# A change to a kernel

A Trainium2 kernel in raw Bass. Each change is traced through the code before it is run; then its result is given, and at the end why.

## The inputs

The reference program's inputs, by name, type and shape:

~~~text
x: float32 [32, 32, 512]
itok_B_0_23: int32 [32]
itok_B_0_2: int32 [32]
L0_cond_W: float32 [512, 512]
L0_cond_b: float32 [512]
L0_cond_lora_As: float32 [32, 512, 16]
L0_cond_lora_Bs: float32 [32, 16, 512]
L0_attn_Wq: float32 [512, 512]
L0_attn_Wk: float32 [512, 128]
L0_attn_Wv: float32 [512, 128]
L0_attn_Wo: float32 [512, 512]
L0_attn_cos: float32 [512, 16]
L0_attn_sin: float32 [512, 16]
L0_cond2_W: float32 [512, 512]
L0_cond2_lora_A: float32 [5, 512, 32]
L0_cond2_lora_B_w: float32 [512, 32]
L0_ffn_router_w: float32 [4, 512]
L0_ffn_A: float32 [4, 16, 512]
L0_ffn_B: float32 [4, 512, 16]
~~~

## The kernel

This version passes the check below. Parts that the changes do not touch are left out, as marked.

~~~python
from contextlib import ExitStack
import numpy as np
import concourse.bass as bass
from concourse import mybir
F32 = mybir.dt.float32
F32R = mybir.dt.float32r
I32 = mybir.dt.int32
ALU = mybir.AluOpType
ACT = mybir.ActivationFunctionType
AX = mybir.AxisListType
P = 128
B, T, D = 32, 32, 512
KT = D // P
G = 4
SEQ = B // G
TOK = SEQ * T
TT = TOK // P
HD, NG, PH = 16, 8, 4
R1, R2 = 16, 32
SLOTS, LABELS = 32, 5
E, R = 4, 16
EW = E * R + E
PAIRS = SEQ // 2
NEG = -3.0e38
STEPS = 9
POOL_SLOTS = 4
C_ID, C_SEL, C_CAUSAL, C_KG, C_SLOT, C_LABEL, C_TRI, C_SIGN, C_N = 0, 128, 384, 416, 420, 428, 432, 464, 465
M_CS, M_BIAS, M_SMALL = 0, 2 * T, 2 * T + KT
M_N = M_SMALL + C_N - C_CAUSAL
W_RAT, W_BW, W_A2T, W_BT, W_N = 0, KT * EW, KT * EW + KT * P, KT * EW + KT * P + 2 * D, KT * EW + KT * P + 3 * D
def rope_rows():
    p = np.arange(P)
    return HD * (NG // 2 * (p // 64) + p % 32 // 8) + 8 * (p // 32 % 2) + p % 8
def shape_constants():
    c = np.zeros((P, C_N), np.float32)
    p = np.arange(P)
    c[:, C_ID:C_ID + P] = np.eye(P)
    c[:, C_SIGN] = np.where(rope_rows() % HD < HD // 2, -1, 1)
    c[:, C_CAUSAL:C_CAUSAL + T] = np.where(np.arange(T)[None] <= (p % T)[:, None], 0, NEG)
    c[:, C_KG:C_KG + NG // 2] = (rope_rows() // HD % (NG // 2))[:, None] == np.arange(NG // 2)
    c[:, C_SLOT:C_SLOT + SEQ] = 2.0 * ((p // R1)[:, None] == np.arange(SEQ))
    c[:, C_LABEL:C_LABEL + 4] = 0.5 * ((p // R2)[:, None] == np.arange(4))
    j_before_e = np.arange(E)[None, :] < np.arange(E)[:, None]
    c[:, C_TRI:C_TRI + 2 * E * E] = np.stack([j_before_e, ~j_before_e], 1).reshape(-1)
    for a in range(4):
        for half in range(2):
            for d in range(HD):
                c[HD * (a + 4 * half) + d, C_SEL + 64 * a + 32 * half + HD * (a % 2) + d] = 1
    return c
def program(nc, xt, xn, idt, wt, wq, wkv, wo, w2, mix_in, small_in, lA, lB, consts, out):
    ctx = ExitStack()
    with ctx:
        def sb(name, shape, dt=F32):
            return ctx.enter_context(nc.sbuf_tensor(name, shape, dt))
        def sem(name):
            return ctx.enter_context(nc.semaphore(name))
        K = sb("K", [P, C_CAUSAL])
        mix = sb("mixed", [P, M_N])
        ids = sb("ids", [1, 2, B], I32)
        Wn = sb("Wn", [P, KT, D])
        W2 = Wn
        WT = [sb(f"WT{i}", [P, KT, D], F32R) for i in "hl"]
        Wqn = sb("Wqn", [P, KT, D])
        Wq = [sb(f"Wq{i}", [P, KT, PH, P], F32R) for i in "hl"]
        Wkv = [sb(f"Wkv{i}", [P, KT, 2, P], F32R) for i in "hl"]
        Won = Wqn
        Wo = [sb(f"Wo{i}", [P, PH, D], F32R) for i in "hl"]
        BT = [sb("BTh", [P, D], F32R),
              sb("BTl", [P, D], F32R)]
        RL = sb("RL", [P, LABELS, KT, EW])
        RS = sb("RS", [P, SEQ, KT, EW])
        xF = [sb(f"xF{i}", [P, KT, TOK]) for i in range(2)]
        xT = [sb(f"xT{i}", [P, KT, TOK], F32R) for i in "hl"]
        A1 = [sb(f"A1{i}", [P, SEQ, R1, KT]) for i in range(2)]
        B1 = [sb(f"B1{i}", [P, D]) for i in range(2)]
        hT = sb("hT", [P, TOK])
        yS = [sb(f"yT{i}", [P, KT, TOK], F32R) for i in "hl"]
        qx = sb("qx", [P, PH, TOK])
        kx = sb("kx", [P, TOK])
        kv = sb("kv", [P, 2, TOK])
        qkc = sb("qkc", [P, PH + 1, TOK])
        qks = sb("qks", [P, PH + 1, TOK])
        sin2 = sb("sin2", [P, T])
        qr = sb("qr", [P, SEQ, PH, T])
        kr = sb("kr", [P, TOK])
        Kbd = sb("Kbd", [P, SEQ, NG // 2, T])
        Vbd = sb("Vbd", [P, SEQ, 2, 2 * HD])
        sm = sb("sm", [P, 2, 2 * NG, T])
        C4 = sm[:].rearrange("p i a b -> p (i a b)")[:, 0:4 * EW].rearrange("p (l n) -> p l n", l=4)
        mx = sb("mx", [P, PAIRS, 2 * NG])
        ex = sb("ex", [P, PAIRS, 2 * NG, T])
        su = sb("su", [P, PAIRS, 2 * NG])
        ri = sb("ri", [P, PAIRS, 2 * NG])
        PT = sb("PT", [P, 2, 4, P])
        RTT = PT[0:EW].rearrange("p i s n -> p (i s n)")[:, 0:D]
        cT = [sb(f"cT{i}", [P, PH, SEQ, T], F32R) for i in "hl"]
        xres = sb("xres", [P, TT, D])
        x1 = sb("x1", [P, 2, TT, D])
        early = x1[:].rearrange("p a t d -> p (a t d)")
        RAT = early[:, W_RAT:W_BW].rearrange("p (c n) -> p c n", c=KT)
        Bw4 = early[:, W_BW:W_A2T].rearrange("p (c m) -> p c m", c=KT)
        A2T = early[:, W_A2T:W_BT].rearrange("p (i k m) -> p i k m", i=2, k=KT)
        Btn = RS[:].rearrange("p s k n -> p (s k n)")[:, 0:D]
        x1T = sb("x1T", [P, TT, KT, P])
        Wkvn = x1T[:].rearrange("p t (k n) m -> p (t k) n m", n=2)
        mid = sb("mid", [P, TT, EW])
        m1 = sb("m1", [P, TT])
        lm = sb("lm", [P, TT, E])
        above = sb("above", [P, TT, E, 2, E])
        rk = sb("rk", [P, TT, E])
        le = sb("le", [P, TT, E])
        gw = sb("gw", [P, TT, E])
        gs = sb("gs", [P, TT])
        gr = sb("gr", [P, TT])
        mg = sb("mg", [P, TT, 2, E * R])
        mgT = sb("mgT", [P, TT, P], F32R)
        bank = [ctx.enter_context(nc.psum_tensor(f"bank{i}", [P, 512], F32)) for i in range(8)]
        FR, SMALL, SC, YB, ZB, XB = bank[0:2], bank[2], bank[3:5], bank[5], bank[6], bank[7]
        d_ids, d_K, d_mix, d_kv, d_o, d_w2, d_small, d_bt, d_xres, d_rs, d_slot_pool = map(
            sem, "d_ids d_K d_mix d_kv d_o d_w2 d_small d_bt d_xres d_rs d_slot_pool".split())
        d_W = [sem(f"d_W{k}") for k in range(KT)]
        d_q = [sem(f"d_q{k}") for k in range(2)]
        d_x = [[sem(f"d_x{i}{h}") for h in range(2)] for i in range(2)]
        d_out = [sem(f"d_out{i}") for i in range(2)]
        d_slot = [sem(f"d_slot{i}") for i in range(2)]
        RTT_ps, RTT_sb, C4_ps, C4_sb, RL_ps, RL_sb, BT_h, zeroed, signed = map(
            sem, "RTT_ps RTT_sb C4_ps C4_sb RL_ps RL_sb BT_h zeroed signed".split())
        WT_h, WT_l, Wq_h, Wq_l, Wkv_h, Wkv_l, Wo_h, Wo_l, BT_l, xT_h, xT_l, yT_h, yT_l, cT_l = map(
            sem, "WT_h WT_l Wq_h Wq_l Wkv_h Wkv_l Wo_h Wo_l BT_l xT_h xT_l yT_h yT_l cT_l".split())
        h_ps, h_sb, y_ps, q_ps, q_sb, kv_ps, kv_sb, kx_sb, k_sin, q_sin, k_cos, q_cos = map(
            sem, "h_ps h_sb y_ps q_ps q_sb kv_ps kv_sb kx_sb k_sin q_sin k_cos q_cos".split())
        k_rope, q_rope, kbd_sb, vs_ps, vbd_sb = map(sem, "k_rope q_rope kbd_sb vs_ps vbd_sb".split())
        sc_ps, masked, maxed, shifted, exped, summed, recip, normed, pt_ps, pt_sb, ctx_ps, ctx_sb = map(
            sem, "sc_ps masked maxed shifted exped summed recip normed pt_ps pt_sb ctx_ps ctx_sb".split())
        wo_ps, x1_sb, x1T_ps, x1T_sb, mid_ps, mid_sb = map(
            sem, "wo_ps x1_sb x1T_ps x1T_sb mid_ps mid_sb".split())
        g_step, g_exp, g_mid, mgT_ps, mgT_h, mgT_l, dl_ps, fin_sb = map(
            sem, "g_step g_exp g_mid mgT_ps mgT_h mgT_l dl_ps fin_sb".split())
        ident = K[:, C_ID:C_ID + P]
        COS, SIN = mix[:, M_CS:M_CS + T], mix[:, M_CS + T:M_CS + 2 * T]
        bias = mix[:, M_BIAS:M_BIAS + KT]
        def small(col, n):
            return mix[:, M_SMALL + col - C_CAUSAL:M_SMALL + col - C_CAUSAL + n]
        def flat(ap):
            return ap.rearrange("p a b -> p (a b)")
        def load_slots(eng, g, seqs, arrived):
            slots = [eng.value_load(ids[0:1, 0, g * SEQ + s:g * SEQ + s + 1], min_val=0, max_val=SLOTS - 1) for s in seqs]
            for s, slot in zip(seqs, slots):
                eng.dma_start(A1[g % 2][:, s].rearrange("p r k -> p (r k)"),
                              lA[bass.ds(slot, 1)].rearrange("a p n -> p (a n)")).then_inc(arrived, 16)
                eng.dma_start(B1[g % 2][R1 * s:R1 * (s + 1), :],
                              lB[bass.ds(slot, 1)].rearrange("a r o -> (a r) o")).then_inc(arrived, 16)
        block = ctx.enter_context(nc.Block())
        @block.sync
        def _(sp):
            xf = xn.rearrange("(g t s) u d -> g t (s u) d", g=G, t=TT)
            of = out.rearrange("(g t s) u d -> g t (s u) d", g=G, t=TT)
            def load_x(g):
                if g >= 2:
                    sp.wait_ge(h_ps, g - 1)
                    sp.wait_ge(xT_l, 2 * (g - 1))
                for h in range(2):
                    sp.dma_start(xF[g % 2][:, 2 * h:2 * h + 2], xt[g, :, 2 * h:2 * h + 2]).then_inc(d_x[g % 2][h], 16)
            def load_labels(g):
                if g:
                    sp.wait_ge(mid_ps, TT * g)
                else:
                    sp.wait_ge(RL_sb, KT)
                    sp.wait_ge(BT_l, 1)
                for s in range(SEQ):
                    label = sp.value_load(ids[0:1, 1, g * SEQ + s:g * SEQ + s + 1], min_val=0, max_val=LABELS - 1)
                    sp.dma_start(RS[:, s].rearrange("p k n -> p (k n)"),
                                 RL[:, bass.ds(label, 1)].rearrange("p a k n -> p (a k n)")).then_inc(d_rs, 16)
            def load_xres(g):
                if g:
                    sp.wait_ge(x1_sb, TT * g)
                for t in range(TT):
                    sp.dma_start(xres[:, t, :], xf[g, t]).then_inc(d_xres, 16)
            def next_slots(g):
                if g >= 2:
                    sp.wait_ge(h_ps, g - 1)
                    sp.wait_ge(y_ps, 2 * (g - 1))
                load_slots(sp, g, range(SEQ), d_slot[g % 2])
            def load_w(k):
                sp.dma_start(Wn[:, k], wt[k]).then_inc(d_W[k], 16)
            def load_ids():
                sp.dma_start(ids[:], idt).then_inc(d_ids, 16)
            def load_wq(i):
                sp.dma_start(Wqn[:, 2 * i:2 * i + 2], wq[:, 2 * i:2 * i + 2]).then_inc(d_q[i], 16)
            def load_constants():
                sp.dma_start(K[:], consts[:, 0:C_CAUSAL]).then_inc(d_K, 16)
            def load_mix():
                sp.dma_start(mix[:], mix_in).then_inc(d_mix, 16)
            def first_slots():
                sp.wait_ge(d_ids, 16)
                load_slots(sp, 0, range(POOL_SLOTS, SEQ), d_slot[0])
            def load_wkv():
                sp.dma_start(Wkvn, wkv).then_inc(d_kv, 16)
            def load_w2():
                sp.wait_ge(WT_l, KT)
                sp.dma_start(W2[:], w2).then_inc(d_w2, 16)
            def load_small():
                sp.dma_start(early[:, 0:W_BT], small_in[:, 0:W_BT]).then_inc(d_small, 16)
            def load_wo():
                sp.wait_ge(Wq_l, KT)
                sp.dma_start(Won[:], wo).then_inc(d_o, 16)
            def load_b():
                sp.dma_start(Btn, small_in[:, W_BT:W_N]).then_inc(d_bt, 16)
            def store_tile(g, t):
                sp.wait_ge(fin_sb, TT * g + t + 1)
                sp.dma_start(of[g, t], x1[:, g % 2, t, :]).then_inc(d_out[g % 2], 16)
            load_mix()
            load_ids()
            load_w(3)
            load_x(0)
            first_slots()
            load_small()
            load_w2()
            load_xres(0)
            load_wkv()
            load_x(1)
            load_wo()
            load_x(2)
            load_b()
            load_constants()
            next_slots(1)
            load_x(3)
            next_slots(2)
            next_slots(3)
            load_labels(0)
            load_labels(1)
            load_xres(1)
            store_tile(0, 0)
            load_xres(2)
            store_tile(0, 1)
            load_labels(2)
            store_tile(1, 0)
            load_xres(3)
            store_tile(1, 1)
            load_labels(3)
            store_tile(2, 0)
            store_tile(2, 1)
            store_tile(3, 0)
            store_tile(3, 1)
            for i in range(2):
                sp.wait_ge(d_out[i], 16 * TT * G // 2)
        @block.scalar
        def _(act):
            def load_w(k):
                act.dma_start(Wn[:, k], wt[k]).then_inc(d_W[k], 16)
            def load_wq(i):
                act.dma_start(Wqn[:, 2 * i:2 * i + 2], wq[:, 2 * i:2 * i + 2]).then_inc(d_q[i], 16)
            def copy(dst, src):
                return nc.scalar.copy(dst, src)
            def load_exp():
                act.wait_ge(zeroed, 1)
                nc.scalar.activation(gs[:], gr[:], ACT.Exp)
            def x_high(g, h):
                act.wait_ge(d_x[g % 2][h], 16 * (g // 2 + 1))
                if g:
                    act.wait_ge(y_ps, 2 * g)
                copy(flat(xT[0][:, 2 * h:2 * h + 2]), flat(xF[g % 2][:, 2 * h:2 * h + 2])).then_inc(xT_h, 1)
            def w_high(k):
                act.wait_ge(d_W[k], 16)
                copy(WT[0][:, k], Wn[:, k]).then_inc(WT_h, 1)
            def wq_high(c):
                act.wait_ge(d_q[c // 2], 16)
                copy(flat(Wq[0][:, c]), Wqn[:, c]).then_inc(Wq_h, 1)
            def wo_high(h):
                act.wait_ge(d_o, 16)
                copy(Wo[0][:, h], Won[:, h]).then_inc(Wo_h, 1)
            def y_high(g, h):
                if g == 0:
                    act.wait_ge(d_mix, 16)
                act.wait_ge(y_ps, 2 * g + h + 1)
                for c in (2 * h, 2 * h + 1):
                    nc.scalar.activation(yS[0][:, c, :], FR[h][:, (c % 2) * TOK:(c % 2 + 1) * TOK], ACT.Identity,
                                         bias=bias[:, c:c + 1]).then_inc(yT_h, 1)
            def swap(dst, src):
                for r in range(0, P, 32):
                    i = copy(dst[r:r + 32], src[r ^ 32:(r ^ 32) + 32])
                return i
            def q_swap(g, h):
                act.wait_ge(q_ps, 2 * g + h + 1)
                swap(flat(qx[:, 2 * h:2 * h + 2]), FR[h][:]).then_inc(q_sb, 1)
            def kv_copy(g):
                act.wait_ge(kv_ps, g + 1)
                copy(flat(kv[:]), SMALL[:]).then_inc(kv_sb, 1)
            def k_swap(g):
                swap(kx[:], SMALL[:, 0:TOK]).then_inc(kx_sb, 1)
            def v_copy(g):
                act.wait_ge(vs_ps, g + 1)
                copy(Vbd[:].rearrange("p s h n -> p (s h n)"), SMALL[:]).then_inc(vbd_sb, 1)
            def rtt_copy():
                act.wait_ge(RTT_ps, 1)
                copy(RTT, YB[0:EW]).then_inc(RTT_sb, 1)
            def b_high():
                act.wait_ge(d_bt, 16)
                nc.scalar.mul(BT[0][:], Btn, 4.0).then_inc(BT_h, 1)
            def rl_copy(k, src):
                act.wait_ge(RL_ps, k + 1)
                copy(RL[:, :, k], src[:, 0:LABELS * EW].rearrange("p (l n) -> p l n", l=LABELS)).then_inc(RL_sb, 1)
            def exp(g, j):
                act.wait_ge(shifted, PAIRS * g + j + 1)
                nc.scalar.activation(flat(ex[:, j]), flat(sm[:, j % 2]), ACT.Exp, scale=HD ** -0.5).then_inc(exped, 1)
            def pt_copy(g, j, src):
                act.wait_ge(pt_ps, PAIRS * g + j + 1)
                copy(flat(PT[:, j % 2]), src[:]).then_inc(pt_sb, 1)
            def ctx_high(g, r, src):
                act.wait_ge(ctx_ps, 2 * g + r + 1)
                copy(cT[0][:, :, 4 * r:4 * r + 4, :].rearrange("p h s t -> p s h t"),
                     src[:].rearrange("p (s h t) -> p s h t", s=4, h=PH)).then_inc(ctx_sb, 1)
            def x1_cols(g, t, src):
                act.wait_ge(x1T_ps, TT * g + t + 1)
                copy(flat(x1T[:, t]), src[:]).then_inc(x1T_sb, 1)
            def gate_exp(g, ts, n=0):
                act.wait_ge(g_step, STEPS * (g + n) + 4)
                nc.scalar.activation(flat(le[:, ts]), flat(lm[:, ts]), ACT.Exp).then_inc(g_exp, 1)
            def mgT_copy(g, ts, src):
                act.wait_ge(mgT_ps, TT * g + ts.stop)
                copy(mgT[:, ts], src[:, 2 * P:4 * P].rearrange("p (t n) -> p t n", t=TT)[:, ts]).then_inc(mgT_h, ts.stop - ts.start)
# ... lines 322 to 385 left out
            pt_copy(1, 1, YB)
            gate_exp(0, slice(0, TT))
            q_swap(2, 0)
            kv_copy(2)
            mgT_copy(0, slice(0, TT), XB)
            k_swap(2)
            ctx_high(1, 0, ZB)
# ... lines 393 to 405 left out
            pt_copy(2, 0, ZB)
            gate_exp(1, slice(0, TT))
            exp(2, 3)
            q_swap(3, 0)
            pt_copy(2, 1, YB)
            q_swap(3, 1)
            kv_copy(3)
            mgT_copy(1, slice(0, TT), XB)
            k_swap(3)
            ctx_high(2, 0, ZB)
# ... lines 416 to 420 left out
            exp(3, 1)
            pt_copy(3, 0, FR[0])
            x1_cols(2, 0, XB)
            x1_cols(2, 1, YB)
            exp(3, 2)
            pt_copy(3, 1, FR[1])
            exp(3, 3)
            ctx_high(3, 0, ZB)
            pt_copy(3, 2, FR[0])
            gate_exp(2, slice(0, TT))
            pt_copy(3, 3, FR[1])
            ctx_high(3, 1, SMALL)
            x1_cols(3, 0, SC[0])
            mgT_copy(2, slice(0, TT), XB)
            gate_exp(3, slice(0, 1))
            x1_cols(3, 1, SC[1])
            gate_exp(3, slice(1, 2), 1)
            mgT_copy(3, slice(0, 1), SC[0])
            mgT_copy(3, slice(1, 2), SC[1])
        @block.gpsimd
        def _(pool):
            def norm(g, j):
                pool.wait_ge(recip, PAIRS * g + j + 1)
                nc.gpsimd.tensor_tensor(ex[:, j], ex[:, j],
                                        ri[:, j, :, None].broadcast_to((P, 2 * NG, T)), ALU.mult).then_inc(normed, 1)
            def shift(g, j):
                pool.wait_ge(maxed, PAIRS * g + j + 1)
                nc.gpsimd.tensor_tensor(sm[:, j % 2], sm[:, j % 2], mx[:, j, :, None].broadcast_to((P, 2 * NG, T)),
                                        ALU.subtract).then_inc(shifted, 1)
            def k_times_cos(g):
                if g == 0:
                    pool.wait_ge(d_mix, 16)
                pool.wait_ge(kv_sb, g + 1)
                nc.gpsimd.tensor_tensor(qkc[:, PH].rearrange("p (s t) -> p s t", t=T), kv[:, 0].rearrange("p (s t) -> p s t", t=T),
                                        COS[:, None, :].broadcast_to((P, SEQ, T)), ALU.mult).then_inc(k_cos, 1)
            def k_times_sin(g):
                if g == 0:
                    pool.wait_ge(signed, 1)
                pool.wait_ge(kx_sb, g + 1)
                nc.gpsimd.tensor_tensor(qks[:, PH].rearrange("p (s t) -> p s t", t=T), kx[:].rearrange("p (s t) -> p s t", t=T),
                                        sin2[:, None, :].broadcast_to((P, SEQ, T)), ALU.mult).then_inc(k_sin, 1)
            def k_sum(g):
                pool.wait_ge(k_sin, g + 1)
                pool.wait_ge(k_cos, g + 1)
                nc.gpsimd.tensor_tensor(kr[:], qkc[:, PH], qks[:, PH], ALU.add).then_inc(k_rope, 1)
            def q_sum(g, h):
                pool.wait_ge(q_sin, 2 * g + h + 1)
                pool.wait_ge(q_cos, 2 * g + h + 1)
                s = slice(2 * h, 2 * h + 2)
                nc.gpsimd.tensor_tensor(qr[:, :, s, :].rearrange("p s h t -> p h s t"),
                                        qkc[:, s].rearrange("p h (s t) -> p h s t", t=T),
                                        qks[:, s].rearrange("p h (s t) -> p h s t", t=T), ALU.add).then_inc(q_rope, 1)
            def k_blocks(g, r):
                pool.wait_ge(k_rope, g + 1)
                nc.gpsimd.tensor_tensor(Kbd[:, 4 * r:4 * r + 4],
                                        kr[:, 4 * T * r:4 * T * (r + 1)].rearrange("p (s t) -> p s t", t=T)[:, :, None].broadcast_to((P, 4, NG // 2, T)),
                                        small(C_KG, NG // 2)[:, None, :, None].broadcast_to((P, 4, NG // 2, T)), ALU.mult).then_inc(kbd_sb, 1)
            def wkv_high():
                pool.wait_ge(d_kv, 16)
                nc.gpsimd.tensor_copy(Wkv[0][:], Wkvn).then_inc(Wkv_h, 1)
            def wkv_low():
                pool.wait_ge(Wkv_h, 1)
                nc.gpsimd.tensor_tensor(Wkv[1][:], Wkvn, Wkv[0][:].bitcast(F32), ALU.subtract).then_inc(Wkv_l, 1)
            def wo_low(h):
                pool.wait_ge(Wo_h, h + 1)
                nc.gpsimd.tensor_tensor(Wo[1][:, h], Won[:, h], Wo[0][:, h].bitcast(F32), ALU.subtract).then_inc(Wo_l, 1)
# ... lines 487 to 555 left out
        def _(dve):
            V = nc.vector
            def x_low(g, h):
                dve.wait_ge(xT_h, 2 * g + h + 1)
                V.tensor_tensor(flat(xT[1][:, 2 * h:2 * h + 2]), flat(xF[g % 2][:, 2 * h:2 * h + 2]),
                                flat(xT[0][:, 2 * h:2 * h + 2].bitcast(F32)), ALU.subtract).then_inc(xT_l, 1)
            def w_low(k):
                dve.wait_ge(WT_h, k + 1)
                V.tensor_tensor(WT[1][:, k], Wn[:, k], WT[0][:, k].bitcast(F32), ALU.subtract).then_inc(WT_l, 1)
            def y_low(g, h):
                dve.wait_ge(yT_h, KT * g + 2 * h + 2)
                for c in (2 * h, 2 * h + 1):
                    V.scalar_tensor_tensor(out=yS[1][:, c], in0=FR[h][:, (c % 2) * TOK:(c % 2 + 1) * TOK], scalar=bias[:, c:c + 1],
                                           in1=yS[0][:, c].bitcast(F32), op0=ALU.add, op1=ALU.subtract).then_inc(yT_l, 1)
            def wq_low(c):
                dve.wait_ge(Wq_h, c + 1)
                V.tensor_tensor(flat(Wq[1][:, c]), Wqn[:, c], flat(Wq[0][:, c].bitcast(F32)), ALU.subtract).then_inc(Wq_l, 1)
            def sine_sign():
                dve.wait_ge(d_mix, 16)
                V.tensor_tensor(sin2[:], SIN, small(C_SIGN, 1).broadcast_to((P, T)), ALU.mult).then_inc(signed, 1)
            def c4_blocks():
                dve.wait_ge(C4_ps, 1)
                V.tensor_tensor(C4, XB[:, None, 0:EW].broadcast_to((P, 4, EW)),
                                small(C_LABEL, 4)[:, :, None].broadcast_to((P, 4, EW)), ALU.mult).then_inc(C4_sb, 1)
            def b_low():
                dve.wait_ge(BT_h, 1)
                V.scalar_tensor_tensor(out=BT[1][:], in0=Btn, scalar=4.0, in1=BT[0][:].bitcast(F32),
                                       op0=ALU.mult, op1=ALU.subtract).then_inc(BT_l, 1)
            def ctx_low(g, r, src):
                dve.wait_ge(ctx_sb, 2 * g + r + 1)
                V.tensor_tensor(cT[1][:, :, 4 * r:4 * r + 4, :].rearrange("p h s t -> p s h t"),
                                src[:].rearrange("p (s h t) -> p s h t", s=4, h=PH),
                                cT[0][:, :, 4 * r:4 * r + 4, :].bitcast(F32).rearrange("p h s t -> p s h t"),
                                ALU.subtract).then_inc(cT_l, 1)
            def adapter_mask(g):
                if g == 0:
                    dve.wait_ge(d_mix, 16)
                dve.wait_ge(h_ps, g + 1)
                V.tensor_tensor(hT[:].rearrange("p (q e t) -> p q e t", e=2, t=T),
                                SMALL[:, 0:2 * T].rearrange("p (e t) -> p e t", e=2)[:, None].broadcast_to((P, SEQ // 2, 2, T)),
                                small(C_SLOT, SEQ).rearrange("p (q e) -> p q e", e=2)[:, :, :, None].broadcast_to((P, SEQ // 2, 2, T)),
                                ALU.mult).then_inc(h_sb, 1)
            def mask(g, j):
                dve.wait_ge(sc_ps, PAIRS * g + j + 1)
                if g or j >= 2:
                    dve.wait_ge(exped, PAIRS * g + j - 1)
                V.tensor_tensor(sm[:, j % 2], SC[j % 2][:].rearrange("p (a s) -> p a s", s=T),
                                small(C_CAUSAL, T)[:, None].broadcast_to((P, 2 * NG, T)), ALU.add).then_inc(masked, 1)
            def top(g, j):
                dve.wait_ge(masked, PAIRS * g + j + 1)
                V.tensor_reduce(mx[:, j], sm[:, j % 2], AX.X, ALU.max).then_inc(maxed, 1)
            def sums(g, j):
                dve.wait_ge(exped, PAIRS * g + j + 1)
                V.tensor_reduce(su[:, j], ex[:, j], AX.X, ALU.add).then_inc(summed, 1)
                dve.wait_ge(summed, PAIRS * g + j + 1)
                V.reciprocal(ri[:, j], su[:, j]).then_inc(recip, 1)
            def q_cosine(g, h):
                s = slice(2 * h, 2 * h + 2)
                dve.wait_ge(q_sb, 2 * g + h + 1)
                if g:
                    dve.wait_ge(q_rope, 2 * g)
                V.tensor_tensor(qkc[:, s].rearrange("p h (s t) -> p (h s) t", t=T), FR[h][:].rearrange("p (a t) -> p a t", t=T),
                                COS[:, None, :].broadcast_to((P, 2 * SEQ, T)), ALU.mult).then_inc(q_cos, 1)
            def q_sine(g, h):
                s = slice(2 * h, 2 * h + 2)
                dve.wait_ge(q_sb, 2 * g + h + 1)
                if g:
                    dve.wait_ge(q_rope, 2 * g)
                else:
                    dve.wait_ge(signed, 1)
                V.tensor_tensor(qks[:, s].rearrange("p h (s t) -> p (h s) t", t=T), qx[:, s].rearrange("p h (s t) -> p (h s) t", t=T),
                                sin2[:, None, :].broadcast_to((P, 2 * SEQ, T)), ALU.mult).then_inc(q_sin, 1)
            def residual(g, t, src):
                dve.wait_ge(wo_ps, TT * g + t + 1)
                dve.wait_ge(d_xres, 16 * (TT * g + TT))
                if g >= 2:
                    dve.wait_ge(d_out[g % 2], 16 * TT * (g // 2))
                V.tensor_tensor(x1[:, g % 2, t], src[:], xres[:, t], ALU.add).then_inc(x1_sb, 1)
            def gate_step(ins):
                ins.then_inc(g_step, 1)
# ... lines 636 to 652 left out
            def gate_weigh(g, ts, n=0):
                dve.wait_ge(g_step, STEPS * (g + n) + 6)
                dve.wait_ge(g_exp, g + n + 1)
                gate_step(V.scalar_tensor_tensor(out=gw[:, ts], in0=rk[:, ts], scalar=1.5, in1=le[:, ts],
                                                 op0=ALU.is_lt, op1=ALU.mult))
                dve.wait_ge(g_step, STEPS * (g + n) + 7)
                gate_step(V.tensor_reduce(gs[:, ts], gw[:, ts], AX.X, ALU.add))
                dve.wait_ge(g_step, STEPS * (g + n) + 8)
                gate_step(V.reciprocal(gr[:, ts], gs[:, ts]))
            def gate_rows(g, t, n=0):
                dve.wait_ge(g_step, STEPS * (g + n) + 9)
                for i in range(2):
                    V.scalar_tensor_tensor(out=mg[:, t, i].rearrange("p (e r) -> p e r", e=E),
                                           in0=mid[:, t, 0:E * R].rearrange("p (e r) -> p e r", e=E), scalar=gr[:, t:t + 1],
                                           in1=gw[:, t, :, None].broadcast_to((P, E, R)), op0=ALU.mult,
                                           op1=ALU.mult).then_inc(g_mid, 1)
            def mgT_low(g, ts, src):
                dve.wait_ge(mgT_h, TT * g + ts.stop)
                V.tensor_tensor(mgT[E * R:P, ts], src[E * R:P, 2 * P:4 * P].rearrange("p (t n) -> p t n", t=TT)[:, ts],
                                mgT[E * R:P, ts].bitcast(F32), ALU.subtract).then_inc(mgT_l, ts.stop - ts.start)
            def finish(g, t, src):
                dve.wait_ge(dl_ps, TT * g + t + 1)
                V.tensor_tensor(x1[:, g % 2, t], src[:], x1[:, g % 2, t], ALU.add).then_inc(fin_sb, 1)
# ... lines 676 to 725 left out
            adapter_mask(2)
            top(1, 1)
            residual(0, 0, XB)
            y_low(2, 0)
            mask(1, 2)
            y_low(2, 1)
            mask(1, 3)
            top(1, 2)
            residual(0, 1, YB)
            x_low(3, 0)
            sums(1, 1)
            gate_rank(0, slice(0, TT), XB)
            gate_weigh(0, slice(0, TT))
            gate_rows(0, 0)
            gate_rows(0, 1)
            top(1, 3)
            sums(1, 2)
            q_cosine(2, 0)
            mgT_low(0, slice(0, TT), XB)
            q_sine(2, 0)
            x_low(3, 1)
            ctx_low(1, 0, ZB)
            sums(1, 3)
            finish(0, 0, XB)
            finish(0, 1, YB)
            q_cosine(2, 1)
            q_sine(2, 1)
            mask(2, 0)
            top(2, 0)
            ctx_low(1, 1, ZB)
            sums(2, 0)
            mask(2, 1)
            top(2, 1)
            residual(1, 0, XB)
            adapter_mask(3)
            mask(2, 2)
            mask(2, 3)
            sums(2, 1)
            top(2, 2)
            top(2, 3)
            residual(1, 1, YB)
            y_low(3, 0)
            y_low(3, 1)
            sums(2, 2)
            gate_rank(1, slice(0, TT), XB)
            gate_weigh(1, slice(0, TT))
            gate_rows(1, 0)
            sums(2, 3)
            gate_rows(1, 1)
            q_cosine(3, 0)
            q_sine(3, 0)
            q_cosine(3, 1)
            q_sine(3, 1)
            mgT_low(1, slice(0, TT), XB)
            finish(1, 0, XB)
            finish(1, 1, YB)
            ctx_low(2, 0, ZB)
            mask(3, 0)
            mask(3, 1)
            top(3, 0)
            ctx_low(2, 1, ZB)
            top(3, 1)
            mask(3, 2)
            sums(3, 0)
            residual(2, 0, XB)
            top(3, 2)
            sums(3, 1)
            residual(2, 1, YB)
            mask(3, 3)
            top(3, 3)
            sums(3, 2)
            sums(3, 3)
            ctx_low(3, 0, ZB)
            gate_rank(2, slice(0, TT), XB)
            gate_weigh(2, slice(0, TT))
            residual(3, 0, SC[0])
            gate_rows(2, 0)
            gate_rows(2, 1)
            ctx_low(3, 1, SMALL)
            mgT_low(2, slice(0, TT), XB)
            residual(3, 1, SC[1])
            gate_rank(3, slice(0, 1), SC[0])
            gate_weigh(3, slice(0, 1))
            finish(2, 0, XB)
            gate_rows(3, 0)
            gate_rank(3, slice(1, 2), SC[1], 1)
            gate_weigh(3, slice(1, 2), 1)
            mgT_low(3, slice(0, 1), SC[0])
            gate_rows(3, 1, 1)
            finish(2, 1, YB)
            mgT_low(3, slice(1, 2), SC[1])
            finish(3, 0, SC[0])
            finish(3, 1, SC[1])
        @block.tensor
        def _(pe):
            def mm(dst, lhsT, rhs, start, stop):
                return nc.tensor.matmul(dst, lhsT, rhs, start=start, stop=stop)
            def mm3(dst, lhsT, rhs, start, stop):
                mm(dst, lhsT[0], rhs[0], start, False)
                mm(dst, lhsT[0], rhs[1], False, False)
                return mm(dst, lhsT[1], rhs[0], False, stop)
            def tr(dst, src, n=P):
                return nc.tensor.transpose(dst, src, ident[0:n, 0:n])
            def adapter_in(g):
                pe.wait_ge(d_slot[g % 2], 16 * 2 * (SEQ * (g // 2 + 1) - (0 if g % 2 else POOL_SLOTS)))
                if g == 0:
                    pe.wait_ge(d_slot_pool, 16 * 2 * POOL_SLOTS)
                for h in range(2):
                    pe.wait_ge(d_x[g % 2][h], 16 * (g // 2 + 1))
                w = A1[g % 2][:].rearrange("p s r k -> p (s r) k")
                if g:
                    pe.wait_ge(vbd_sb, g)
                for k in range(KT):
                    for q in range(SEQ // 2):
                        i = mm(SMALL[2 * R1 * q:2 * R1 * (q + 1), 0:2 * T], w[:, 2 * R1 * q:2 * R1 * (q + 1), k],
                               xF[g % 2][:, k, 2 * T * q:2 * T * (q + 1)], k == 0, k == KT - 1)
                i.then_inc(h_ps, 1)
            def y_product(c, k, u, r, first=False):
                nc.tensor.matmul(FR[c // 2][:, (c % 2) * TOK:(c % 2 + 1) * TOK], WT[u][:, k, P * c:P * (c + 1)], xT[r][:, k],
                                 start=first, stop=False, skip_group_check=True)
            def y_first(h):
                for k in (2 * h, 2 * h + 1):
                    pe.wait_ge(WT_h, k + 1)
                    pe.wait_ge(xT_h, h + 1)
                    for c in range(KT):
                        y_product(c, k, 0, 0, c % 2 == 0 and k == 0)
                for k in (2 * h, 2 * h + 1):
                    pe.wait_ge(xT_l, h + 1)
                    for c in range(KT):
                        y_product(c, k, 0, 1)
                    pe.wait_ge(WT_l, k + 1)
                    for c in range(KT):
                        y_product(c, k, 1, 0)
            def y_base(g, c):
                pe.wait_ge(xT_l, 2 * (g + 1))
                pe.wait_ge(q_cos, 2 * (g - 1) + c // 2 + 1)
                for k in range(KT):
                    y_product(c, k, 0, 0, c % 2 == 0 and k == 0)
                    y_product(c, k, 0, 1)
                    y_product(c, k, 1, 0)
            def y_adapter(g, h):
                pe.wait_ge(h_sb, g + 1)
                for c in (2 * h, 2 * h + 1):
                    dst = FR[h][:, (c % 2) * TOK:(c % 2 + 1) * TOK]
                    i = nc.tensor.matmul(dst, B1[g % 2][:, P * c:P * (c + 1)], hT[:], start=False, stop=True, skip_group_check=True)
                i.then_inc(y_ps, 1)
            def q_tile(g, q):
                if g == 0:
                    pe.wait_ge(Wq_l, KT)
                pe.wait_ge(yT_l, KT * (g + 1))
                dst = FR[q // 2][:, (q % 2) * TOK:(q % 2 + 1) * TOK]
                for c in range(KT):
                    i = mm3(dst, [w[:, c, q] for w in Wq], [z[:, c] for z in yS], c == 0, c == KT - 1)
                if q % 2:
                    i.then_inc(q_ps, 1)
            def kv_tile(g, n):
                if g == 0:
                    pe.wait_ge(Wkv_l, 1)
                pe.wait_ge(yT_l, KT * (g + 1))
                for c in range(KT):
                    i = mm3(SMALL[:, TOK * n:TOK * (n + 1)], [w[:, c, n] for w in Wkv], [z[:, c] for z in yS], c == 0, c == KT - 1)
                if n:
                    i.then_inc(kv_ps, 1)
            def v_spread(g):
                if g == 0:
                    pe.wait_ge(d_K, 16)
                pe.wait_ge(kx_sb, g + 1)
                for s in range(SEQ):
                    for a in range(4):
                        i = mm(SMALL[T * a:T * (a + 1), 64 * s:64 * (s + 1)], kv[:, 1, T * s:T * (s + 1)],
                               K[:, C_SEL + 64 * a:C_SEL + 64 * (a + 1)], True, True)
                i.then_inc(vs_ps, 1)
            def fold_router():
                pe.wait_ge(d_small, 16)
                pe.wait_ge(d_w2, 16)
                for c in range(KT):
                    i = mm(YB[0:EW], RAT[:, c], W2[:, c], c == 0, c == KT - 1)
                i.then_inc(RTT_ps, 1)
            def fold_label_b():
                for c in range(KT):
                    i = mm(XB[:, 0:EW], Bw4[:, c], RAT[:, c], c == 0, c == KT - 1)
                i.then_inc(C4_ps, 1)
            def fold_labels(k, dst):
                pe.wait_ge(RTT_sb, 1)
                pe.wait_ge(C4_sb, 1)
                pe.wait_ge(d_K, 16)
                if k == 3:
                    pe.wait_ge(RL_sb, 1)
                mm(dst[:, 0:LABELS * EW], RTT[:, P * k:P * (k + 1)], ident[0:EW, None, 0:EW].broadcast_to((EW, LABELS, EW)), True, False)
                mm(dst[:, 0:4 * EW], A2T[:, 0, k], C4.rearrange("p l n -> p (l n)"), False, False)
                mm(dst[:, 4 * EW:LABELS * EW], A2T[:, 1, k], C4[:, 3], False, True).then_inc(RL_ps, 1)
            def scores(g, r):
                pe.wait_ge(q_rope, 2 * g + 2)
                if g or r:
                    pe.wait_ge(masked, PAIRS * g + 2 * r)
                pe.wait_ge(kbd_sb, 2 * g + r + 1)
                for s in range(4):
                    for i in range(2):
                        rows = slice(P // 2 * i, P // 2 * (i + 1))
                        m = mm(SC[i][:, P * s:P * (s + 1)], qr[rows, 4 * r + s].rearrange("p h t -> p (h t)"),
                               Kbd[rows, 4 * r + s].rearrange("p g t -> p (g t)"), True, True)
                        if s == 3:
                            m.then_inc(sc_ps, 1)
            def p_transposes(g, j, dst):
                if g == 0 and j < 2:
                    pe.wait_ge(RL_sb, KT)
                if 0 < g < G - 1 and j >= 2:
                    pe.wait_ge(fin_sb, TT * g)
                pe.wait_ge(normed, PAIRS * g + j + 1)
                for s in range(4):
                    i = tr(dst[:, P * s:P * (s + 1)], flat(ex[:, j])[:, P * s:P * (s + 1)])
                i.then_inc(pt_ps, 1)
            def context(g, r, dst):
                pe.wait_ge(pt_sb, PAIRS * g + 2 * (r + 1))
                pe.wait_ge(vbd_sb, g + 1)
                if r:
                    pe.wait_ge(cT_l, 2 * g + 1)
                for s in range(4):
                    for q in range(NG // 2):
                        half, rows = q // 2, slice(2 * T * (q % 2), 2 * T * (q % 2 + 1))
                        i = mm(dst[2 * HD * q:2 * HD * (q + 1), P * s:P * (s + 1)], Vbd[rows, 4 * r + s, half],
                               PT[rows, half, s], True, True)
                i.then_inc(ctx_ps, 1)
            def project(g, t, half, dst):
                pe.wait_ge(cT_l, 2 * g + t + 1)
                if g == 0:
                    pe.wait_ge(Wo_l, PH)
                for h in (2 * half, 2 * half + 1):
                    i = mm3(dst[:], [c[:, h, 4 * t:4 * t + 4].rearrange("p s t -> p (s t)") for c in cT],
                            [w[:, h] for w in Wo], h == 0, h == PH - 1)
                if half:
                    i.then_inc(wo_ps, 1)
            def x1_transposes(g, t, dst):
                pe.wait_ge(x1_sb, TT * g + t + 1)
                for k in range(KT):
                    i = tr(dst[:, P * k:P * (k + 1)], x1[:, g % 2, t, P * k:P * (k + 1)])
                i.then_inc(x1T_ps, 1)
            def mid_logits(g, t, dst):
                pe.wait_ge(x1T_sb, TT * g + t + 1)
                pe.wait_ge(d_rs, 16 * SEQ * (g + 1))
                for k in range(KT):
                    for s in range(4):
                        i = mm(dst[T * s:T * (s + 1), P * t:P * t + EW], x1T[:, t, k, T * s:T * (s + 1)], RS[:, 4 * t + s, k],
                               k == 0, k == KT - 1)
                i.then_inc(mid_ps, 1)
            def mid_transpose(g, t, dst):
                pe.wait_ge(g_mid, 2 * (TT * g + t + 1))
                tr(dst[:, P * (TT + t):P * (TT + t + 1)], flat(mg[:, t])).then_inc(mgT_ps, 1)
            def delta(g, t, dst, copied=TT):
                pe.wait_ge(mgT_l, TT * g + copied)
                if g == 0:
                    pe.wait_ge(BT_l, 1)
                mm(dst[:], mgT[:, t], BT[0][:], True, False)
                mm(dst[:], mgT[:, t], BT[1][:], False, True).then_inc(dl_ps, 1)
            y_first(0)
            y_first(1)
            adapter_in(0)
            y_adapter(0, 0)
            y_adapter(0, 1)
            fold_router()
            fold_label_b()
            q_tile(0, 2)
            q_tile(0, 0)
            q_tile(0, 1)
            q_tile(0, 3)
            kv_tile(0, 0)
            kv_tile(0, 1)
            y_base(1, 0)
            fold_labels(0, ZB)
            fold_labels(1, YB)
            fold_labels(2, XB)
            fold_labels(3, ZB)
            v_spread(0)
            scores(0, 0)
            adapter_in(1)
            y_base(1, 2)
            y_base(1, 1)
            y_base(1, 3)
            y_adapter(1, 0)
            y_adapter(1, 1)
            scores(0, 1)
            kv_tile(1, 0)
            kv_tile(1, 1)
            q_tile(1, 0)
            q_tile(1, 1)
            q_tile(1, 2)
            q_tile(1, 3)
            p_transposes(0, 0, ZB)
            p_transposes(0, 1, YB)
            y_base(2, 0)
            y_base(2, 1)
            context(0, 0, ZB)
            p_transposes(0, 2, YB)
            p_transposes(0, 3, XB)
            v_spread(1)
            scores(1, 0)
            context(0, 1, ZB)
            y_base(2, 2)
            project(0, 0, 0, XB)
            y_base(2, 3)
            adapter_in(2)
            project(0, 0, 1, XB)
            y_adapter(2, 0)
            y_adapter(2, 1)
            scores(1, 1)
            project(0, 1, 0, YB)
            project(0, 1, 1, YB)
            kv_tile(2, 0)
            q_tile(2, 0)
            x1_transposes(0, 0, XB)
            x1_transposes(0, 1, YB)
            p_transposes(1, 0, ZB)
            mid_logits(0, 0, XB)
            mid_logits(0, 1, XB)
            p_transposes(1, 1, YB)
            q_tile(2, 1)
            kv_tile(2, 1)
            mid_transpose(0, 0, XB)
            mid_transpose(0, 1, XB)
            context(1, 0, ZB)
            q_tile(2, 2)
            q_tile(2, 3)
            delta(0, 0, XB)
            y_base(3, 0)
            delta(0, 1, YB)
            y_base(3, 1)
            p_transposes(1, 2, YB)
            p_transposes(1, 3, XB)
            v_spread(2)
            context(1, 1, ZB)
            scores(2, 0)
            project(1, 0, 0, XB)
            project(1, 0, 1, XB)
            project(1, 1, 0, YB)
            y_base(3, 2)
            adapter_in(3)
            scores(2, 1)
            project(1, 1, 1, YB)
            y_base(3, 3)
            y_adapter(3, 0)
            x1_transposes(1, 0, XB)
            y_adapter(3, 1)
            x1_transposes(1, 1, YB)
            p_transposes(2, 0, ZB)
            mid_logits(1, 0, XB)
            mid_logits(1, 1, XB)
            p_transposes(2, 1, YB)
            q_tile(3, 0)
            q_tile(3, 1)
            q_tile(3, 2)
            q_tile(3, 3)
            kv_tile(3, 0)
            kv_tile(3, 1)
            mid_transpose(1, 0, XB)
            mid_transpose(1, 1, XB)
            context(2, 0, ZB)
            delta(1, 0, XB)
            delta(1, 1, YB)
            v_spread(3)
            p_transposes(2, 2, YB)
            p_transposes(2, 3, XB)
            scores(3, 0)
            context(2, 1, ZB)
            project(2, 0, 0, XB)
            scores(3, 1)
            project(2, 0, 1, XB)
            project(2, 1, 0, YB)
            project(2, 1, 1, YB)
            p_transposes(3, 0, FR[0])
            x1_transposes(2, 0, XB)
            x1_transposes(2, 1, YB)
            p_transposes(3, 1, FR[1])
            mid_logits(2, 0, XB)
            mid_logits(2, 1, XB)
            context(3, 0, ZB)
            p_transposes(3, 2, FR[0])
            p_transposes(3, 3, FR[1])
            project(3, 0, 0, SC[0])
            project(3, 0, 1, SC[0])
            context(3, 1, SMALL)
            mid_transpose(2, 0, XB)
            x1_transposes(3, 0, SC[0])
            mid_transpose(2, 1, XB)
            project(3, 1, 0, SC[1])
            project(3, 1, 1, SC[1])
            mid_logits(3, 0, SC[0])
            delta(2, 0, XB)
            x1_transposes(3, 1, SC[1])
            delta(2, 1, YB)
            mid_logits(3, 1, SC[1])
            mid_transpose(3, 0, SC[0])
            mid_transpose(3, 1, SC[1])
            delta(3, 0, SC[0], 1)
            delta(3, 1, SC[1])
def kernel(**inputs):
    import concourse.bacc as bacc
    from concourse.bass_utils import run_bass_kernel_spmd
    a = {k: np.asarray(v) for k, v in inputs.items()}
    def tiles(w):
        return w.reshape(KT, P, -1).transpose(1, 0, 2)
    x = a["x"]
    bw, a2, fB = a["L0_cond2_lora_B_w"], a["L0_cond2_lora_A"], a["L0_ffn_B"]
    rat = tiles(np.concatenate([a["L0_ffn_A"].reshape(E * R, D), a["L0_ffn_router_w"]], 0).T).reshape(P, -1)
    bw4 = np.tile(tiles(bw), (1, 1, 4)).reshape(P, -1)
    a2t = np.concatenate([a2[i:i + 4].transpose(0, 2, 1).reshape(4 * R2, D) for i in range(2)], 1)
    bt = np.tile(fB.transpose(0, 2, 1).reshape(E * R, D), (2, 1))
    rows = rope_rows()
    cs = [a[n][0:T].T[rows % HD] for n in ("L0_attn_cos", "L0_attn_sin")]
    laid = [
        ("xt", x.reshape(G, TOK, KT, P).transpose(0, 3, 2, 1)),
        ("xn", x),
        ("idt", np.stack([a["itok_B_0_23"], a["itok_B_0_2"]])[None]),
        ("wt", a["L0_cond_W"].T.reshape(KT, P, D)),
        ("wq", tiles(a["L0_attn_Wq"].reshape(D, NG, PH, HD).transpose(0, 2, 1, 3).reshape(D, PH, P)[:, :, rows].reshape(D, D))),
        ("wkv", tiles(np.stack([a["L0_attn_Wk"][:, rows], a["L0_attn_Wv"]], 1).reshape(D, 2 * P)).reshape(P, KT, 2, P)),
        ("wo", a["L0_attn_Wo"].reshape(NG, PH, HD, D).transpose(0, 2, 1, 3).reshape(P, PH, D)),
        ("w2", tiles(a["L0_cond2_W"])),
        ("mix", np.concatenate([*cs, a["L0_cond_b"].reshape(KT, P).T, shape_constants()[:, C_CAUSAL:]], 1)),
        ("small", np.concatenate([rat, bw4, a2t, bt], 1)),
        ("la", a["L0_cond_lora_As"].reshape(SLOTS, KT, P, R1).transpose(0, 2, 3, 1).reshape(SLOTS, P, R1 * KT)),
        ("lb", a["L0_cond_lora_Bs"]),
        ("constants", shape_constants()),
    ]
    nc = bacc.Bacc("TRN2", target_bir_lowering=False, num_devices=1)
    arrays, args = {}, []
    for name, v in laid:
        arrays[name] = np.ascontiguousarray(v)
        args.append(nc.dram_tensor(name, arrays[name].shape, mybir.dt.from_np(arrays[name].dtype), kind="ExternalInput").ap())
    args.append(nc.dram_tensor("out", (B, T, D), F32, kind="ExternalOutput").ap())
    program(nc, *args)
    r = run_bass_kernel_spmd(nc, [arrays], core_ids=[0])
    return r.results[0]["out"]
~~~

## The check

Each version is built for the chip and then run in the instruction-level simulator with its race detector on. The run must end, and the outputs must be finite and agree with the reference within bounds. A version can fail by a data race, a semaphore race, a deadlock, NaN or inf, wrong values, a read of memory that it has not written, or a refusal by the build. The simulator fills memory that was never written with NaN and refuses most reads of bytes that still belong to an earlier tile. The race detector takes semaphore waits and drains, with what follows from them, as order. Queue order serves between TensorE's matmuls and transposes, except in the row-tile case below; on another engine it does not order a compute instruction's write after an earlier compute instruction's read, whatever the distance. It also counts as data races, when nothing orders them, two engines on one PSUM bank and 32-partition quadrant, reads included; two matmuls from different row tiles of one tiling mode into one bank and quadrant; and two Pool instructions in which different Q7 cores both read or both write the same 16 partitions, the cores being counted from each operand's start partition. A wait on an engine's compute instruction covers its earlier compute instructions. Most reads of SBUF or PSUM bytes last written under another tensor's name are refused, padding included.

## Change 1, to the kernel above

~~~diff
--- before.py
+++ after.py
@@ -127,8 +127,8 @@
             sem, "RTT_ps RTT_sb C4_ps C4_sb RL_ps RL_sb BT_h zeroed signed".split())
         WT_h, WT_l, Wq_h, Wq_l, Wkv_h, Wkv_l, Wo_h, Wo_l, BT_l, xT_h, xT_l, yT_h, yT_l, cT_l = map(
             sem, "WT_h WT_l Wq_h Wq_l Wkv_h Wkv_l Wo_h Wo_l BT_l xT_h xT_l yT_h yT_l cT_l".split())
-        h_ps, h_sb, y_ps, q_ps, q_sb, kv_ps, kv_sb, kx_sb, k_sin, q_sin, k_cos, q_cos = map(
-            sem, "h_ps h_sb y_ps q_ps q_sb kv_ps kv_sb kx_sb k_sin q_sin k_cos q_cos".split())
+        h_ps, h_sb, y_half, y_ps, q_ps, q_sb, kv_ps, kv_sb, kx_sb, k_sin, q_sin, k_cos, q_cos = map(
+            sem, "h_ps h_sb y_half y_ps q_ps q_sb kv_ps kv_sb kx_sb k_sin q_sin k_cos q_cos".split())
         k_rope, q_rope, kbd_sb, vs_ps, vbd_sb = map(sem, "k_rope q_rope kbd_sb vs_ps vbd_sb".split())
         sc_ps, masked, maxed, shifted, exped, summed, recip, normed, pt_ps, pt_sb, ctx_ps, ctx_sb = map(
             sem, "sc_ps masked maxed shifted exped summed recip normed pt_ps pt_sb ctx_ps ctx_sb".split())
@@ -864,11 +864,20 @@
                     y_product(c, k, 0, 1)
                     y_product(c, k, 1, 0)
             def y_adapter(g, h):
-                pe.wait_ge(h_sb, g + 1)
-                for c in (2 * h, 2 * h + 1):
-                    dst = FR[h][:, (c % 2) * TOK:(c % 2 + 1) * TOK]
-                    i = nc.tensor.matmul(dst, B1[g % 2][:, P * c:P * (c + 1)], hT[:], start=False, stop=True, skip_group_check=True)
-                i.then_inc(y_ps, 1)
+                if h:
+                    pe.wait_ge(y_half, g + 1)
+                else:
+                    pe.wait_ge(h_sb, g + 1)
+                for n in range(2):
+                    for e in ((1, 0) if h else (0, 1)):
+                        rows, b = slice(P // 2 * e, P // 2 * (e + 1)), e ^ h
+                        i = nc.tensor.matmul(FR[b][:, n * TOK + P * e:n * TOK + P * (e + 1)],
+                                             B1[g % 2][rows, P * (2 * b + n):P * (2 * b + n + 1)], hT[rows, P * e:P * (e + 1)],
+                                             start=False, stop=True, skip_group_check=True)
+                        if h and n:
+                            i.then_inc(y_ps, 1)
+                if h == 0:
+                    i.then_inc(y_half, 1)
             def q_tile(g, q):
                 if g == 0:
                     pe.wait_ge(Wq_l, KT)
~~~

### Trace

1. Hunk 1 declares one new semaphore, `y_half`. Hunk 2 rewrites `y_adapter`: each full K=128, N=256 matmul becomes two K=64, N=128 matmuls on row halves. It touches banks `FR[0]` and `FR[1]`, reads `B1[g % 2]` and `hT`, waits on `h_sb` or `y_half`, and moves both `y_ps` increments into the `h=1` call.

2. Loop by hand, with TOK=256 and P=128. The index is `b = e ^ h`, the destination columns start at `256n + 128e`, and the weight chunk is `c = 2b + n`.
h=0:
- n=0, e=0: FR[0][:, 0:128], rows 0:64, c=0
- n=0, e=1: FR[1][:, 128:256], rows 64:128, c=2
- n=1, e=0: FR[0][:, 256:384], rows 0:64, c=1
- n=1, e=1: FR[1][:, 384:512], rows 64:128, c=3, increments `y_half`

h=1, order e=(1,0):
- n=0, e=1: FR[0][:, 128:256], rows 64:128, c=0
- n=0, e=0: FR[1][:, 0:128], rows 0:64, c=2
- n=1, e=1: FR[0][:, 384:512], rows 64:128, c=1, increments `y_ps`
- n=1, e=0: FR[1][:, 256:384], rows 0:64, c=3, increments `y_ps`

Eight 128-column pieces cover both banks once each. `y_product` puts chunk c at `FR[c // 2]`, column `(c % 2) * TOK`, which matches b and n.

3. Do the dropped products matter? `adapter_mask` multiplies by `small(C_SLOT, SEQ)`, which is `2.0 * ((p // R1) == s)`. Rows 0:64 belong to sequences 0 to 3, tokens 0:128. Rows 64:128 belong to sequences 4 to 7, tokens 128:256. `hT[rows, P*e:P*(e+1)]` keeps exactly those diagonal blocks, and the dropped blocks are zero. `B1` rows `R1*s:R1*(s+1)` follow the same split. The sums are the same for g=0 through g=3.

4. Operand legality. `B1[rows]` and `hT[rows]` start at the same partition, 0 or 64. The Trainium skill, "TensorE: Matmul & The Clock Gate", states that the row tile position follows the operands' start partition at 0/32/64/96 and the column position follows the output's start. The output starts at partition 0 with M=128 and N=128 inside one bank. Both operands are fp32 in SBUF, written under their own names by `load_slots` and `adapter_mask`.

5. Written bits. All eight matmuls use `start=False`. The bank is cleared by `y_product(c, k, 0, 0, c % 2 == 0 and k == 0)`. In the program order, c=0 precedes c=1 and c=2 precedes c=3 for every g, for example `y_base(1, 0)`, `(1, 2)`, `(1, 1)`, `(1, 3)`. Now h=0 also writes FR[1], so the clearing `y_base` calls, c=0 and c=2, must come before it; here all four calls do:
- g=0: `y_first(0)` and `y_first(1)` cover every c before `y_adapter(0, 0)`.
- g=1: `y_base(1, 3)` comes before `y_adapter(1, 0)`.
- g=2: `y_base(2, 3)` comes before `adapter_in(2)` and `y_adapter(2, 0)`.
- g=3: `y_base(3, 3)` stands directly before `y_adapter(3, 0)`.

The bits are therefore set, and each piece accumulates. Between the calls at g=3 stands `x1_transposes(1, 0, XB)`, which touches bank 7 only.

6. Do two row tiles meet in one bank unordered? The Trainium skill, "PSUM — Partial Sum Buffer", warns that different row tiles writing one bank and quadrant collide. Within h=0, FR[0] gets only rows 0:64 and FR[1] only rows 64:128. Within h=1 the assignment is swapped. Across the calls each bank sees both tiles. `i.then_inc(y_half, 1)` sits on the last h=0 matmul, `pe.wait_ge(y_half, g + 1)` opens h=1, and a wait on an engine's compute instruction covers its earlier compute instructions. That wait orders all four h=0 writes before any h=1 write.

7. Across groups: h=1 of g writes FR[0] from rows 64:128, and h=0 of g+1 writes it from rows 0:64. Between them `q_tile` waits `yT_l >= KT*(g+1)`, which follows `y_low`, `y_high` and `y_ps >= 2g+2`. The chain covers both h=1 increments.

8. Neighbours in the PE queue. `y_base(3, 3)` is full-array, a different tiling mode, so by the check's rule queue order serves. `scores` uses 64-row tiles, but into SC, banks 3 and 4. At g=1, `scores(0, 1)` follows `y_adapter(1, 1)` in other banks. `context(g, r)` uses 64-row operands into ZB or SMALL. `p_transposes(3, j, FR[...])` come after the `q_tile(3, ...)` waits. No 64-row write from another function lands in banks 0 or 1.

9. Readers of FR. `y_high(g, 0)` waits `y_ps >= 2g+1`, then reads FR[0]. That increment sits on the n=1, e=1 matmul of h=1, the last write to FR[0], and it covers the earlier ones. The matmul that may still run writes FR[1], another bank. `y_high(g, 1)` waits `2g+2`, the last FR[1] write. `y_low` follows through `yT_h`. Could a reader of the previous contents still be in FR[1] when h=0 writes it? `y_base(g, 2)` waits `q_cos >= 2(g-1)+2`, which follows `q_sb` and `q_swap`, and it precedes h=0 on the PE sequencer. At g=0 nothing reads FR earlier.

10. Counts of `y_ps`. There are still two increments per g, giving 2, 4, 6 and 8. The two incrementing matmuls are in different row tiles: could they be taken as unordered, so that `y_ps >= 2g+1` is met by either? The TensorE page states that matmuls start and end in program order, row-tiled ones included, so the FR[0] increment arrives first. The printed `scores` has the same shape on `sc_ps`, consistent with that statement, though the ordering claim rests on the page.

11. Waits on `y_ps` that protect buffers. `next_slots` waits `y_ps >= 2(g-1)` before overwriting `B1`, and `x_high` waits `2g`. Both are even values, reached on the last matmul of a group, so every `B1` and `xT` read is covered. The overwrite of `hT` by `adapter_mask(g+1)` waits `h_ps >= g+2`, an increment on a later PE matmul in `adapter_in(g+1)`, which covers the adapter reads.

12. `y_half` and deadlock. It has one incrementer and one waiter, values 1 to 4, each increment earlier in the same queue than its wait. The removed `h_sb` wait for h=1 is implied by h=0. `y_ps = 2g+1` now arrives later, in h=1. For g=0 to 2 the two calls are adjacent. For g=3, `x1_transposes(1, 0, XB)` lies between them and waits `x1_sb >= 3`. That value comes from `residual(1, 0, XB)`, which DVE issues before `adapter_mask(3)`. Since h=0 waited on `h_sb >= 4`, it is already met, and no cycle forms. Parts of the ACT and DVE orders, the Pool order and `gate_rank` are left out; none of the printed waits depends on them here.

13. Semaphore count: 11 + 4 + 2 + 4 + 2 + 2 + 9 + 14 + 13 + 5 + 12 + 6 + 8 = 92, one more than before and well under 256 per core. No SBUF or PSUM space is added.

14. Weighing. Values, coverage and accumulation hold, and no fault is certain on any schedule. The riskiest new access is the second row tile writing FR[0] and FR[1] in h=1, closed by `pe.wait_ge(y_half, g + 1)`. A residual doubt is how the detector treats `y_ps` increments from two row tiles, closed by in-order matmul completion. The forecast is that the version passes.

Verdict before the run: it passes the check (chance of passing: 88 in 100).

### Result

The version passed the check. It also gave the right result on a Trainium2 chip.

## Why change 1 passed

A near version failed with a data race:

~~~text
PsumBankConflict: PSUM bank conflict (core 0): PE WRITE(bank1) and the earlier PE WRITE(bank1) both use PSUM bank 1, partitions 0-31, and nothing orders them: the earlier instruction is PE instruction #68 and engine PE is only synchronized with PE instructions through #64. PSUM collision: two Tensor Engine matmuls from different row tiles (stationary operands at SBUF partitions 64 and 0, tiling mode 64x128) write the same PSUM bank quadrant (partitions 0-127 and 0-127) without ordering. The PE array runs different row tiles of one tiling mode concurrently; on trn2 this is NRT error 1004 (PSUM_COLLISION) at 4 or more fp32 columns per matmul and silently wrong sums at 1-2 columns.
[cut]
~~~

From that version to this one (the hunks that bear on the fault; 4 others are left out):

~~~diff
--- before.py
+++ after.py
@@ -128,6 +128,6 @@
         WT_h, WT_l, Wq_h, Wq_l, Wkv_h, Wkv_l, Wo_h, Wo_l, BT_l, xT_h, xT_l, yT_h, yT_l, cT_l = map(
             sem, "WT_h WT_l Wq_h Wq_l Wkv_h Wkv_l Wo_h Wo_l BT_l xT_h xT_l yT_h yT_l cT_l".split())
-        h_ps, h_sb, y_ps, q_ps, q_sb, kv_ps, kv_sb, kx_sb, k_sin, q_sin, k_cos, q_cos = map(
-            sem, "h_ps h_sb y_ps q_ps q_sb kv_ps kv_sb kx_sb k_sin q_sin k_cos q_cos".split())
+        h_ps, h_sb, y_half, y_ps, q_ps, q_sb, kv_ps, kv_sb, kx_sb, k_sin, q_sin, k_cos, q_cos = map(
+            sem, "h_ps h_sb y_half y_ps q_ps q_sb kv_ps kv_sb kx_sb k_sin q_sin k_cos q_cos".split())
         k_rope, q_rope, kbd_sb, vs_ps, vbd_sb = map(sem, "k_rope q_rope kbd_sb vs_ps vbd_sb".split())
         sc_ps, masked, maxed, shifted, exped, summed, recip, normed, pt_ps, pt_sb, ctx_ps, ctx_sb = map(
@@ -864,14 +864,19 @@
                     y_product(c, k, 0, 1)
                     y_product(c, k, 1, 0)
-            def y_adapter(g):
-                pe.wait_ge(h_sb, g + 1)
-                for swap in range(2):
-                    for n in range(2):
-                        for e in range(2):
-                            rows, c = slice(P // 2 * e, P // 2 * (e + 1)), 2 * (e ^ swap) + n
-                            i = nc.tensor.matmul(FR[c // 2][:, (c % 2) * TOK + P * e:(c % 2) * TOK + P * (e + 1)],
-                                                 B1[g % 2][rows, P * c:P * (c + 1)], hT[rows, P * e:P * (e + 1)],
-                                                 start=False, stop=True, skip_group_check=True)
-                i.then_inc(y_ps, 2)
+            def y_adapter(g, h):
+                if h:
+                    pe.wait_ge(y_half, g + 1)
+                else:
+                    pe.wait_ge(h_sb, g + 1)
+                for n in range(2):
+                    for e in ((1, 0) if h else (0, 1)):
+                        rows, b = slice(P // 2 * e, P // 2 * (e + 1)), e ^ h
+                        i = nc.tensor.matmul(FR[b][:, n * TOK + P * e:n * TOK + P * (e + 1)],
+                                             B1[g % 2][rows, P * (2 * b + n):P * (2 * b + n + 1)], hT[rows, P * e:P * (e + 1)],
+                                             start=False, stop=True, skip_group_check=True)
+                        if h and n:
+                            i.then_inc(y_ps, 1)
+                if h == 0:
+                    i.then_inc(y_half, 1)
             def q_tile(g, q):
                 if g == 0:
~~~

The weak place is the switch from `h=0` to `h=1`, where each `FR` bank changes row tile. The rule comes from the Trainium skill, "PSUM — Partial Sum Buffer", and the message agrees with it: matmuls from different row tiles of one tiling mode may not write one bank and quadrant unordered, even at disjoint columns. Queue order does not separate them.

In the near version, `swap=0` ends with `n=1, e=1`, `c=3`: `FR[1]` from rows 64:128. `swap=1` opens with `n=0, e=0`, `c=2`: `FR[1]` from rows 0:64, with no wait between them. That matches bank 1 and stationary partitions 64 and 0. `y_first` issues 24 + 24 matmuls and `adapter_in(0)` issues 16, 64 in all, so #64 is likely the matmul behind `h_ps` and so `h_sb`. #68 is then likely the fourth adapter matmul, that `c=3` write.

The passing version still writes each bank from both tiles. `i.then_inc(y_half, 1)` on the last `h=0` matmul and `pe.wait_ge(y_half, g + 1)` order the two halves. Inside one call, `b = e ^ h` keeps one tile per bank. The order `(1, 0)` finishes `FR[0]` first, so `y_ps >= 2 * g + 1` still marks that bank complete. The reordering without the wait was not run.

The trace in hindsight. Step 6 decided it: it named the row-tile rule and closed it with `pe.wait_ge(y_half, g + 1)`, the line the near version lacks.

Step 12 is false in "none of the printed waits depends on them here". No `y_high` call is printed, yet those calls wait on the delayed `y_ps` and feed the wait on `yT_h` in `y_low`. Steps 7 and 9 rest on the same left-out calls.

The column ranges of step 2 and the 92 semaphores of step 13 recount correctly. The pass settles the doubt of steps 10 and 14: the detector accepted `y_ps` increments from two row tiles.

To carry over. When a full-array matmul is split into 64-row tiles, list the bank and the operand start partition of each matmul in issue order.
